# A change to a kernel

A Trainium2 kernel in raw Bass. Each change is traced through the code before it is run; then its result is given, and at the end why.

## The inputs

The reference program's inputs, by name, type and shape:

~~~text
x: float32 [16, 256, 512]
ctx_2048: float32 [16, 256, 512]
L0_attn_Wq: float32 [512, 1024]
L0_attn_Wk: float32 [512, 256]
L0_attn_Wv: float32 [512, 256]
L0_attn_Wo: float32 [1024, 512]
L0_attn_lambda_q1: float32 [32]
L0_attn_lambda_k1: float32 [32]
L0_attn_lambda_q2: float32 [32]
L0_attn_lambda_k2: float32 [32]
L0_attn_gn_w: float32 [1024]
L0_attn_gn_b: float32 [1024]
L0_xattn_QW: float32 [256, 256]
L0_xattn_Qb: float32 [256]
L0_xattn_KW: float32 [256, 256]
L0_xattn_Kb: float32 [256]
L0_xattn_VW: float32 [256, 256]
L0_xattn_Vb: float32 [256]
L0_ffn_router_w: float32 [64, 512]
L0_ffn_w1: float32 [64, 192, 512]
L0_ffn_v1: float32 [64, 192, 512]
L0_ffn_w2: float32 [64, 192, 512]
~~~

## The kernel

This version passes the check below. Parts that the changes do not touch are left out, as marked.

~~~python
import math
from contextlib import ExitStack
import numpy as np
import concourse.bass as bass
from concourse import mybir
FP32 = mybir.dt.float32
BF16 = mybir.dt.bfloat16
I32 = mybir.dt.int32
ALU = mybir.AluOpType
ACT = mybir.ActivationFunctionType
AX = mybir.AxisListType
P = 128
B, T, D = 16, 256, 512
H, KV, DH = 16, 4, 32
TT = T // P
KC = D // P
HD = 2 * DH
# ... lines 18 to 24 stand in the diff
ROW = D + EXPERTS
PAIRS = EXPERTS // 2
QUADS = PAIRS // 2
# ... lines 28 to 30 left out
SCALE = 1.0 / math.sqrt(DH)
MASKED = 1e30
STEPS = [0, 0, 10, 5, 9]
HALFWAY = [0, 0, 2, 3, 9]
SLOTS = 8
W13, W2A, W2B = 2 * KC * 2 * FF, 2 * D, D
# ... lines 37 to 46 stand in the diff
             ("wo_sb", [P, UNITS, D]), ("oT", [P, UNITS, T]),
             ("wx_sb", [P, 3, TT, T]), ("ct", [P, TT, D]), ("xn2", [P, TT, D]), ("qx", [P, 2, D])]
AT, SLAB = {}, 0
for _name, _shape in SLAB_PLAN:
    AT[_name] = SLAB
    SLAB += 4 * math.prod(_shape[1:])
SLOT_AT = [n * SLOT_BYTES for n in range(6)] + [AT["wo_sb"], AT["wx_sb"]]
assert AT["qT"] == 3 * SLOT_BYTES and AT["wo_sb"] == 6 * SLOT_BYTES and AT["wx_sb"] >= 7 * SLOT_BYTES
assert SLAB == AT["wx_sb"] + SLOT_BYTES
class Ring:
    def __init__(self, banks, names, before, lead, per, r):
        self.names, self.done, self.at = names, 0, {}
        before = dict(before)
        for n, name in enumerate(names):
            bank = banks[(lead + n) % len(banks)]
# ... lines 62 to 64 left out
    def __getitem__(self, name):
        bank, turn = self.at[name]
# ... lines 67 to 70 left out
        return self[name]
    def ended(self):
        assert self.done == len(self.names)
# ... lines 74 to 83 stand in the diff
        sums[0], sums[1] = ["gvar", "kx0", "kx1"], ["wo0", "wo1", "vx0", "route0", "route1"]
    for s in range(UNITS + 2):
        if s2 and 1 <= s <= UNITS:
# ... lines 87 to 94 stand in the diff
    def __init__(self, key, stages, used):
        self.key, self.stages, self.names = key, stages, turn_names(stages)
        self.before = [dict(u) for u in used[0]]
        self.lead = list(used[1])
        repeats = B - 3 if key == "loop" else 1
        for k, names in enumerate(self.names):
            banks = self.BANKS[k]
            assert key != "loop" or len(names) % len(banks) == 0
            for n in range(len(names)):
                bank = banks[(self.lead[k] + n) % len(banks)]
                used[0][k][bank] = used[0][k].get(bank, 0) + repeats
            used[1][k] = (self.lead[k] + repeats * len(names)) % len(banks)
    def at(self, r):
        r = r if self.key == "loop" else None
        return [Ring(self.BANKS[k], names, self.before[k], self.lead[k], len(names) // len(self.BANKS[k]), r)
                for k, names in enumerate(self.names)]
    def first(self, stage):
        return self.key == stage - 2
def all_rounds():
    used = ([{}, {}], [0, 0])
    stages = {-1: (1,), 0: (1, 2), 1: (1, 2, 3), "loop": (1, 2, 3, 4), B - 1: (2, 3, 4), B: (3, 4), B + 1: (4,)}
    return {key: Round(key, s, used) for key, s in stages.items()}
ROUNDS = all_rounds()
class Place:
    def __init__(self, nc, slab, base):
        self.nc, self.slab, self.base = nc, slab, base
# ... lines 121 to 127 stand in the diff
        stack.enter_context(nc.sbuf_tensor("slab", [P, SLAB // 4], FP32))
        place = Place(nc, SLAB, base)
        w_slot = [place.at(f"w_slot{n}", [P, WPAIR], at) for n, at in enumerate(SLOT_AT)]
        w_in = [[stack.enter_context(nc.semaphore(f"{name}_in{n}")) for n in range(SLOTS)] for name in ("w13", "w2")]
# ... lines 132 to 138 stand in the diff
    to = w_slot[k % SLOTS][:, 0:W13].rearrange("p (a n) -> p a n", a=2)
    sp.dma_start(to, wexp[k, 0:2].rearrange("a p n -> p a n")).then_inc(w_in[0][k % SLOTS], 16)
def load_output(sp, w_slot, wexp, w_in, k):
# ... lines 142 to 153 stand in the diff
    ident = tab[:, IDENT:IDENT + P]
    ident_b = sb("ident_b", [P, P], BF16)
    tri_b = sb("tri_b", [P, 2, P], BF16)
    average, spread = sb("average", [P, DH]), sb("spread", [P, P])
    gnw, gnb = sb("gnw", [P, UNITS]), sb("gnb", [P, UNITS])
    half = sb("half", [P, UNITS])
    prod, dots, lam, neglam = sb("prod", [P, 2, DH]), sb("dots", [P, 2]), sb("lam", [P, 2]), sb("neglam", [P, 1])
# ... lines 161 to 167 stand in the diff
    kx, vx = sb("kx", [P, 2, D]), sb("vx", [P, 4, T])
    pr, prT = sb("pr", [P, 4, D]), sb("prT", [P, 4, D])
    row = sb("row", [P, TT, ROW])
    rT = sb("rT", [P, KC, T])
    st6, mv, ve, rstd = sb("st6", [P, 6, 6]), sb("mv", [P, 6, 2]), sb("ve", [P, 6]), sb("rstd", [P, 6])
    low, den, rden = (sb(n, [P, 2, 8]) for n in ("low", "den", "rden"))
    cmul = sb("cmul", [P, 2, 4])
    go6, gmv = sb("go6", [P, UNITS, 6]), sb("gmv", [P, UNITS, 2])
# ... lines 176 to 180 left out
    consts_in, later_in = sem("consts_in"), sem("later_in")
    wqkv_in = [sem(f"wqkv_in{n}") for n in range(3)]
    made = sem("made")
    zeroed, spare_done = sem("zeroed"), sem("spare_done")
    lam_exp = sem("lam_exp")
    x_in, xT_in, ctx_in, x1_load = sem("x_in"), sem("xT_in"), sem("ctx_in"), sem("x1_load")
    averager = sem("averager")
    chunks_in, part_in, mean_in, centred = sem("chunks_in"), sem("part_in"), sem("mean_in"), sem("centred")
    full = {n: sem(f"bank{n}_full") for n in range(4, 8)}
# ... lines 190 to 196 stand in the diff
    gstat, gdev_in, groot, gdone = sem("gstat"), sem("gdev_in"), sem("groot"), [sem("gdone_first"), sem("gdone_later")]
    xmax, xnorm = sem("xmax"), sem("xnorm")
    row_in, rmax_in = sem("row_in"), sem("rmax_in")
    sorted_in = sem("sorted_in")
    out_done, row_done = sem("out_done"), sem("row_done")
    step = [None] + [sem(f"step{n}") for n in range(1, 5)]
    def begin(eng, ring, name):
        bank, turn = ring.next(name)
        eng.wait_ge(free[bank], turn)
        return psum[:, bank, :], full[bank]
    def filled(eng, ring, name):
        bank, turn = ring[name]
        eng.wait_ge(full[bank], turn)
        return psum[:, bank, :], free[bank]
    def emptied(eng, ring, name):
        bank, turn = ring[name]
        eng.wait_ge(free[bank], turn + 1)
    def rounds(fori, body, halves=False):
        loop = ROUNDS["loop"]
# ... lines 216 to 231 left out
    def _(sp):
        def rows_of(a, i):
            return a[bass.ds(i * T, T), :].rearrange("(t p) d -> p t d", p=P)
# ... lines 235 to 238 left out
        sp.dma_start(tab[:, :], tabs).then_inc(consts_in, 16)
        sp.dma_start(col[:, :], cols).then_inc(consts_in, 16)
        projection(1)
        sp.dma_start(xT[:, :, :], xturn[0]).then_inc(xT_in, 16)
        projection(2)
        sp.dma_start(xt[:, :, :], rows_of(x, 0)).then_inc(x_in, 16)
        for dst, src in ((wo_sb[:, :, :], wo), (wx_sb[:, :, :, :], wx), (wr_sb[:, :, :], wr)):
            sp.dma_start(dst, src).then_inc(later_in, 16)
        sp.dma_start(ct[:, :, :], rows_of(ctx, 0)).then_inc(ctx_in, 16)
# ... lines 248 to 250 left out
        def weights(n):
            load_hidden(sp, w_slot, wexp, w_in, n)
            load_output(sp, w_slot, wexp, w_in, n)
        def body(r, rd, more=True):
            turns, sums = rd.at(r)
            if 3 in rd.stages:
                b = r - 1
                if not rd.first(3):
# ... lines 259 to 261 left out
                    alone(sp)
                    bank, turn = turns["rT1"]
                    sp.wait_ge(full[bank], turn)
# ... lines 265 to 272 stand in the diff
                bank, turn = ROUNDS[B - 1].at(B - 1)[1][f"pv{UNITS - 1}"]
                sp.wait_ge(full[bank], turn)
                for n in range(3, 6):
                    weights(n)
                bank, turn = sums["wo1"]
                sp.wait_ge(full[bank], turn)
                weights(6)
                bank, turn = sums["vx1"]
                sp.wait_ge(full[bank], turn)
                weights(7)
            if 4 in rd.stages:
# ... lines 284 to 302 stand in the diff
                sp.dma_start(rows_of(out, r - 1), x1[:, :, :]).then_inc(out_done, 16)
        for r in range(-1, 2):
            body(r, ROUNDS[r])
# ... lines 306 to 310 left out
        sp.wait_ge(out_done, 16 * B)
        sp.wait_ge(row_done, 16 * B)
    @block.gpsimd
    def _(pool):
        nc.gpsimd.memset(average[:, :], 1.0 / D).then_inc(averager, 1)
        nc.gpsimd.memset(spread[:, :], 1.0 / DH).then_inc(averager, 1)
# ... lines 317 to 321 left out
        def body(r, rd, part="ab", more=True):
            turns, sums = rd.at(r)
            s1, s2, s3 = (n in rd.stages for n in (1, 2, 3))
            def root(later, b, n):
                k, per = 2 * later + n, (2 * TT if later else TT)
                pool.wait_ge(stats[later], b * per + (n + 1))
                alone(pool)
# ... lines 329 to 342 stand in the diff
                for t in range(TT):
                    for h in range(2):
                        s, k = slice(t * P, P + 2 * t * P), 4 * t + 2 * h
# ... lines 346 to 365 left out
            if s3:
                root(1, r - 1, 1)
            for s in range(2, UNITS):
# ... lines 369 to 382 stand in the diff
                nc.gpsimd.tensor_copy(v[:, :, :], v_next[:, :, :]).then_inc(v_in, 1)
        rounds(nc.gpsimd.Fori, body, halves=True)
    @block.scalar
    def _(act):
        def body(r, rd, part="ab", more=True):
            turns, sums = rd.at(r)
            s1, s2, s3, s4 = (n in rd.stages for n in (1, 2, 3, 4))
# ... lines 390 to 397 left out
                ins.then_inc(head_done[h], 1)
            def turned(j):
                for h in range(2):
# ... lines 401 to 409 stand in the diff
            def context_key(n):
                ps, freed = filled(act, sums, f"kx{n}")
                nc.scalar.activation(kx[:, n, :], ps, ACT.Identity, bias=col[:, KB + n:KB + n + 1]).then_inc(freed, 1)
            def query(n):
                ps, freed = filled(act, sums, f"qx{n}")
                nc.scalar.activation(qx[:, n, :], ps, ACT.Identity, bias=neg_qb[:, n:n + 1], scale=-1.0).then_inc(freed, 1)
            def context_weights(q):
# ... lines 417 to 419 left out
                bank, _ = sums[f"x{q}"]
                nc.scalar.activation(pr[:, q, :], psum[:, bank, :], ACT.Exp, bias=lowx[:, q:q + 1], scale=-1.0,
                                     accum_out=denx[:, q:q + 1]).then_inc(free[bank], 1)
            def route(t):
                act.wait_ge(rmax_in, (r - 2) * TT + (t + 1))
                bank, k = sums[f"route{t}"][0], 2 * TT + t
                nc.scalar.activation(pexp[:, t, :], psum[:, bank, 0:EXPERTS], ACT.Exp, bias=rnm[:, t:t + 1],
                                     scale=rstd[:, k:k + 1], accum_out=rden1[:, t:t + 1]).then_inc(free[bank], 1)
# ... lines 428 to 432 left out
            def unit(s, between=None):
                if s2 and s < UNITS:
                    exponentials(s, 1)
                if between:
                    between()
                if s2 and s + 1 < UNITS:
                    exponentials(s + 1, 0)
                if s2 and 1 <= s <= UNITS:
                    turned(s - 1)
# ... lines 442 to 444 left out
            def gap2():
                if s4:
                    act.wait_ge(sorted_in, (r - 2) * (2 * CAP // 8) + 1)
# ... lines 448 to 456 stand in the diff
                        context_weights(q)
            last = s3 and not s1 and not s2
            if "a" in part:
                if rd.key == -1:
                    for n in range(3):
                        act.wait_ge(chunks_in, n + 1)
                        nc.scalar.copy(part_sum[:, n % 2, :], psum[:, n % 2, :]).then_inc(part_in, 1)
                    act.wait_ge(made, 3)
# ... lines 465 to 468 left out
                if rd.key == 0:
                    ps, freed = filled(act, sums, "cpw")
                    nc.scalar.copy(part_sum[:, 0, 0:EXPERTS], ps[:, 0:EXPERTS]).then_inc(freed, 1)
# ... lines 472 to 481 left out
                    route(0)
                    route(1)
                unit(1)
# ... lines 485 to 491 stand in the diff
            if last:
                gap2()
# ... lines 494 to 503 stand in the diff
            if s2:
                exponentials(UNITS - 1, 1)
            if s3:
                halves(sums, "vx1", vx[:, 2:4, :])
            if s2:
                turned(UNITS - 2)
# ... lines 510 to 524 stand in the diff
        vec = nc.vector
        dve.wait_ge(consts_in, 16 * 2)
        vec.tensor_tensor(prod[:, 0, :], col[:, LAM:LAM + DH], col[:, LAM + DH:LAM + 2 * DH], ALU.mult)
        vec.tensor_tensor(prod[:, 1, :], col[:, LAM + 2 * DH:LAM + 3 * DH], col[:, LAM + 3 * DH:LAM + 4 * DH],
                          ALU.mult).then_inc(made, 1)
# ... lines 530 to 533 left out
        vec.tensor_copy(tri_b[:, :, :], tab[:, TRI:TRI + 2 * P].rearrange("p (a b) -> p a b", a=2)).then_inc(made, 1)
        dve.wait_ge(made, 2)
        vec.tensor_reduce(dots[:, :], prod[:, :, :], AX.X, ALU.add).then_inc(made, 1)
        vec.tensor_copy(keycol[:, :], tab[:, KEY0:KEY0 + TT]).then_inc(made, 1)
        def constants_later():
            dve.wait_ge(lam_exp, 1)
            vec.scalar_tensor_tensor(out=neglam[:, :], in0=lam[:, 1:2], scalar=LAMBDA_INIT, in1=lam[:, 0:1],
                                     op0=ALU.subtract, op1=ALU.subtract).then_inc(made, 1)
            dve.wait_ge(made, 5)
            dve.wait_ge(zeroed, 3)
        def body(r, rd, part="ab", more=True):
# ... lines 545 to 552 left out
            def measure(later, n, src, b):
                k = 2 * later + n
                vec.bn_stats(st6[:, k, :], src).then_inc(measured[later], 1)
                per = 2 * TT if later else TT
                dve.wait_ge(measured[later], b * per + (n + 1))
                alone(dve)
                vec.bn_aggr(mv[:, k, :], st6[:, k, :]).then_inc(stats[later], 1)
            def normalise(later, n, src, dst, b):
                k, per = 2 * later + n, (2 * TT if later else TT)
                dve.wait_ge(rooted[later], b * per + (n + 1))
                vec.tensor_scalar(dst, src, mv[:, k, 0:1], rstd[:, k:k + 1], ALU.subtract, ALU.mult).then_inc(normed[later], 1)
# ... lines 564 to 591 stand in the diff
                    at = 4 * t + 2 * h
                    ins = vec.tensor_reduce(low[:, j % 2, at:at + 2], psum[:, 2 * h:2 * h + 2, t * P:P + 2 * t * P],
                                            AX.X, ALU.min)
                ins.then_inc(head_low[h], 1)
            def reciprocals(j):
# ... lines 597 to 599 left out
                vec.tensor_scalar(cmul[:, j % 2, :], rd_[:, :, 1], neglam[:, 0:1], None, ALU.mult).then_inc(share_in, 1)
# ... lines 601 to 610 left out
            def collected(j):
                ps, freed = filled(dve, sums, f"pv{j}")
                vec.bn_stats(go6[:, j, :], ps[:, 0:T])
                vec.tensor_copy(oT[:, j, :], ps[:, 0:T]).then_inc(freed, 1)
            def unit(s):
                if s2 and s < UNITS:
                    lowest(s, 1)
                if s2 and 1 <= s <= UNITS:
                    difference(s - 1)
                if s2 and s + 1 < UNITS:
                    lowest(s + 1, 0)
                if s2 and 2 <= s < UNITS + 2:
                    collected(s - 2)
                if s2 and s < UNITS:
                    reciprocals(s)
# ... lines 626 to 673 left out
            def lowest_context(*queries):
                if s3:
                    for q in queries:
                        ps, _ = filled(dve, sums, f"x{q}")
                        vec.tensor_reduce(lowx[:, q:q + 1], ps, AX.X, ALU.min).then_inc(xmax, 1)
# ... lines 679 to 706 left out
            def first_half():
# ... lines 708 to 742 left out
                if s4:
                    for t in range(TT):
# ... lines 745 to 749 left out
                        vec.scalar_tensor_tensor(out=rnm[:, t:t + 1], in0=rmx[:, t:t + 1], scalar=-1.0, in1=rstd[:, k:k + 1],
                                                 op0=ALU.mult, op1=ALU.mult).then_inc(rmax_in, 1)
# ... lines 752 to 775 left out
            unit(2)
            if s3 and not last:
# ... lines 778 to 808 stand in the diff
            sort(*end)
            mixed(0)
# ... lines 811 to 818 left out
            unit(9)
            if s2:
# ... lines 821 to 832 stand in the diff
        rounds(nc.vector.Fori, body, halves=True)
        dve.wait_ge(sorted_in, B * (2 * CAP // 8) + 1)
    @block.tensor
    def _(pe):
        for n in range(4, 8):
            pe.sem_inc(free[n], 1)
        def mm(out_, lhsT, rhs, start, stop):
            return nc.tensor.matmul(out_, lhsT, rhs, start=start, stop=stop)
        def body(r, rd):
            turns, sums = rd.at(r)
            s1, s2, s3, s4 = (n in rd.stages for n in (1, 2, 3, 4))
            def turn(name, pieces):
                ps, done = begin(pe, turns, name)
                for n, piece in enumerate(pieces):
                    ins = nc.tensor.transpose(ps[:, n * P:(n + 1) * P], piece, ident)
                ins.then_inc(done, 1)
            def product(name, groups, n=BANK):
                ps, done = begin(pe, sums, name)
                for g, pairs in enumerate(groups):
                    for k, (lhsT, rhs) in enumerate(pairs):
                        ins = mm(ps[:, g * n:(g + 1) * n], lhsT, rhs, k == 0, k == len(pairs) - 1)
                ins.then_inc(done, 1)
            def scores(pairs):
# ... lines 856 to 862 left out
                for t in range(TT):
                    for j, q in maps:
# ... lines 865 to 867 left out
                        if t == 1:
                            ins.then_inc(head_full[q // 2], 1)
# ... lines 870 to 873 left out
            def weigh(j):
# ... lines 875 to 878 left out
                ps, done = begin(pe, sums, f"pv{j}")
                for k in range(TT):
                    for h in range(2):
                        g = 2 * (j // 4) + h
                        ins = nc.tensor.matmul(ps[h * HD:(h + 1) * HD, k * P:T], v[:, k, g * HD:(g + 1) * HD],
                                               diffT[:, j % 2, h, k * T:k * T + T - k * P], start=(k == 0), stop=(k == 1),
                                               skip_group_check=True)
# ... lines 886 to 899 stand in the diff
            def turn_weights(q):
                pe.wait_ge(xnorm, (r - 1) * 4 + (q + 1))
# ... lines 902 to 909 stand in the diff
                ps, done = begin(pe, sums, f"x{q}")
                mm(ps, qx[:, 0, q * P:(q + 1) * P], kx[:, 0, :], True, False)
                mm(ps, qx[:, 1, q * P:(q + 1) * P], kx[:, 1, :], False, True).then_inc(done, 1)
            heads = tab[:, HEADS:HEADS + P]
            def chunk_sums(n):
                pe.wait_ge(wqkv_in[n], 16)
                if n >= 2:
                    pe.wait_ge(part_in, n - 1)
                for c in range(KC):
                    ins = nc.tensor.matmul(psum[c * DH:(c + 1) * DH, n % 2, :], average[:, :], wqkv_sb[:, c, n * BANK:(n + 1) * BANK],
                                           start=True, stop=True, skip_group_check=True)
                ins.then_inc(chunks_in, 1)
            def means(n):
                pe.wait_ge(part_in, n + 1)
                if n >= 2:
                    pe.wait_ge(centred, n - 1)
                mm(psum[:, 2 + n % 2, :], spread[:, :], part_sum[:, n % 2, :], True, True).then_inc(mean_in, 1)
            def visit(s):
# ... lines 928 to 933 stand in the diff
                    weigh(j)
            def late(s):
                if s2 and 1 <= s <= UNITS:
                    turn_difference(s - 1)
            def turn_result():
                for t in range(TT):
                    pe.wait_ge(measured[1], (r - 2) * (2 * TT) + (TT + t + 1))
# ... lines 941 to 991 left out
            def turn_keys():
                pe.wait_ge(row_in, r - 1)
                ps, done = begin(pe, turns, "keyT")
# ... lines 995 to 997 left out
                ins.then_inc(done, 1)
            visit(2)
            collect(0)
            if s4 and not last:
# ... lines 1002 to 1015 stand in the diff
                for n in range(2):
                    product(f"qx{n}", [[(wx_sb[:, 0, t, n * P:(n + 1) * P], xn2[:, t, :]) for t in range(TT)]])
            if last:
                turn_keys()
# ... lines 1020 to 1026 stand in the diff
                    emptied(pe, sums, name)
                context_scores(0)
                context_scores(1)
# ... lines 1030 to 1044 stand in the diff
                turn_weights(0)
                turn_weights(1)
            collect(5)
            if s3:
                context_v(1)
            late(7)
            if s3:
# ... lines 1052 to 1064 stand in the diff
                emptied(pe, sums, "vx0")
                emptied(pe, sums, "vx1")
# ... lines 1067 to 1086 stand in the diff
                ring.ended()
        rounds(nc.tensor.Fori, body)
    block_context.__exit__(None, None, None)
def experts(nc, st, psum, wexp, out, table, toks, found, tab, w_slot, w_in):
    def sb(name, shape, dt=FP32):
        return st.enter_context(nc.sbuf_tensor(name, shape, dt))
    def sem(name):
        return st.enter_context(nc.semaphore(name))
# ... lines 1095 to 1376 left out
def constants():
    tabs = np.zeros((P, TAB), np.float32)
    tabs[:, IDENT:IDENT + P] = np.eye(P)
    tri = np.where(np.arange(P)[None, :] > np.arange(P)[:, None] % HD, MASKED, 0.0)
    tabs[:, TRI:TRI + 2 * P] = np.tile(tri, (1, 2))
# ... lines 1382 to 1394 stand in the diff
    tabs[1:EXPERTS:2, SPARE:SPARE + CAP] += P
    for n in range(2):
        tabs[:, SPCOL + n] = TOKENS + n * P + np.arange(P)
    return tabs
def chunks(w):
    return np.ascontiguousarray(w.reshape(-1, P, w.shape[-1]).transpose(1, 0, 2))
def kernel(x, ctx_2048, L0_attn_Wq, L0_attn_Wk, L0_attn_Wv, L0_attn_Wo, L0_attn_lambda_q1, L0_attn_lambda_k1,
# ... lines 1402 to 1405 left out
    heads = np.array([[4 * (2 * (j // 4) + h) + j % 4 for h in range(2)] for j in range(UNITS)]).reshape(-1)
    pairs = np.concatenate([np.arange(0, DH, 2), np.arange(1, DH, 2)])
    inner = np.concatenate([i * DH + pairs for i in range(2)])
    q_cols = (heads[:, None] * HD + inner[None, :]).reshape(-1)
    k_cols = (np.arange(KV)[:, None] * HD + inner[None, :]).reshape(-1)
# ... lines 1411 to 1415 left out
    cols = np.concatenate([columns(a["L0_attn_gn_w"][o_rows]), columns(a["L0_attn_gn_b"][o_rows]),
# ... lines 1417 to 1423 left out
    wexp = np.concatenate([w13.reshape(PAIRS, P, W13), w2a.reshape(PAIRS, P, W2A), w2b.reshape(PAIRS, P, W2B)], axis=2)
    wexp = wexp.reshape(PAIRS, P, 3, THIRD).transpose(0, 2, 1, 3)
    arrays = {
# ... lines 1427 to 1433 stand in the diff
        "cols": cols,
        "tabs": constants(),
        "wexp": wexp,
    }
    arrays = {k: np.ascontiguousarray(v) for k, v in arrays.items()}
    nc = bacc.Bacc("TRN2", target_bir_lowering=False, num_devices=1)
    args = [nc.dram_tensor(k, v.shape, FP32, kind="ExternalInput").ap() for k, v in arrays.items()]
# ... lines 1441 to 1446 stand in the diff
~~~

## The check

Each version is built for the chip and then run in the instruction-level simulator with its race detector on. The run must end, and the outputs must be finite and agree with the reference within bounds. A version can fail by a data race, a semaphore race, a deadlock, NaN or inf, wrong values, a read of memory that it has not written, or a refusal by the build. The simulator fills memory that was never written with NaN and refuses most reads of bytes that still belong to an earlier tile.

## Change 1, to the kernel above

~~~diff
--- before.py
+++ after.py
@@ -18,7 +18,8 @@
 UNITS = H // 2
 NQK = 2 * H * DH + 2 * KV * DH
 NQKV = NQK + KV * HD
-ROPE_PARTS = [(0, 512), (512, 512), (1024, 256)]
+BLOCKS = 5
+OTHER = [d ^ DH // 2 for d in range(DH)]
 BANK = 512
 EXPERTS, TOPK, FF, CAP = 64, 8, 192, 64
 TOKENS = B * T
@@ -37,10 +38,10 @@
 WPAIR = W13 + W2A + W2B
 THIRD = WPAIR // 3
 SLOT_BYTES = WPAIR * 4
-IDENT, TRI, HEADS, COS, SIN, KEY0, SPARE, SPCOL, TAB = 0, 128, 384, 512, 640, 768, 770, 834, 836
+IDENT, TRI, HEADS, COS, SIN, KEY0, SPARE, SPCOL, TAB = 0, 128, 384, 512, 768, 1024, 1026, 1090, 1092
 GW, GB, QB, KB, VB, LAM, COLS = 0, 8, 16, 18, 20, 22, 150
 SLAB_PLAN = [("wqkv_sb", [P, KC, NQKV]), ("xt", [P, TT, D]), ("part", [P, 2, BANK]), ("xT", [P, KC, T]),
-             ("rope1", [P, 2, BANK]), ("rope2", [P, 2, BANK]), ("qk", [P, TT, NQK]),
+             ("rope1", [P, 2, 2, T]), ("rope2", [P, 2, 2, T]), ("rope_k", [P, 2, 2, T]), ("rbc", [P, T]), ("cosr", [P, T]), ("sinr", [P, T]), ("gap", [P, 768]),
              ("qT", [P, UNITS, T]), ("kT", [P, 2, T]), ("ex", [P, 2, 4, 3 * P]), ("diff", [P, 2, 2, 3 * P]),
              ("diffT", [P, 2, 2, 3 * P]), ("spare", [P, 2048]), ("v", [P, TT, KV * HD]), ("v_next", [P, TT, KV * HD]),
              ("pad", [P, 2048]),
@@ -74,10 +75,10 @@
 def turn_names(stages):
     s1, s2, s3, s4 = (n in stages for n in (1, 2, 3, 4))
     last = s3 and not s1 and not s2
-    turns = [["rT0", "rT1"] * s4, [], ["keyT"] * s4, [], [], [], [], ["pT0", "pT1"] * s3, [], ["qT3"] * s1]
-    sums = [["gvar", "kx0", "kx1", "vx0"] * s3, ["route0", "route1"] * s4 + ["wo0", "wo1"] * s3, ["qa0", "qb0"] * s1,
-            ["kv0"] * s1 + ["qx0", "qx1"] * s3, ["qa1"] * s1 + ["x0", "x1"] * s3, ["qb1"] * s1 + ["x2", "x3"] * s3,
-            ["kv1"] * s1, ["vx1"] * s3, ["h0"] * s3, ["gmean"] * s2 + ["h1"] * s3]
+    turns = [["rT0", "rT1"] * s4, [], ["keyT"] * s4, [], [], [], [], ["pT0", "pT1"] * s3, [], ["gmean"] * s2]
+    sums = [["gvar", "kx0", "kx1", "vx0"] * s3, ["route0", "route1"] * s4 + ["wo0", "wo1"] * s3, ["v0", "rp4"] * s1,
+            ["rp0"] * s1 + ["qx0", "qx1"] * s3, ["rp1"] * s1 + ["x0", "x1"] * s3, ["rp2"] * s1 + ["x2"] * s3,
+            ["v1"] * s1 + ["x3"] * s3, ["vx1"] * s3, ["h0"] * s3, ["rp3"] * s1 + ["h1"] * s3]
     if stages == (1, 2):
         sums[0] = ["cpw", "cmw"]
     if last:
@@ -87,8 +88,7 @@
             turns[s] += [f"dT{s - 1}{h}" for h in range(2)]
         if s2 and 2 <= s:
             sums[s] = [f"pv{s - 2}"] + sums[s]
-    turns[UNITS - 1] += ["pT2", "pT3"] * s3 + ["kT", "qT0"] * s1
-    turns[UNITS] += ["qT1", "qT2"] * s1
+    turns[UNITS - 1] += ["pT2", "pT3"] * s3
     return sum(turns, []), sum(sums, [])
 class Round:
     BANKS = ([4, 5], [6, 7])
@@ -121,7 +121,7 @@
     def at(self, name, shape, offset):
         assert offset + 4 * math.prod(shape[1:]) <= self.slab, name
         return self.nc.alloc_sbuf_tensor_at(name, shape, FP32, offset=self.base + offset)
-def build(nc, x, xturn, ctx, wqkv, wo, wx, wr, cols, tabs, wexp, out, table, toks):
+def build(nc, x, xturn, ctx, wqkv, wo, wx, wr, cols, tabs, wexp, out, table, toks, factors):
     with ExitStack() as stack:
         psum = stack.enter_context(nc.psum_tensor("psum", [P, 8, BANK], FP32))
         base = (nc.sbuf_base + 31) // 32 * 32
@@ -132,7 +132,7 @@
         found = stack.enter_context(nc.sbuf_tensor("found", [EXPERTS, CAP], FP32))
         tab = stack.enter_context(nc.sbuf_tensor("tab", [P, TAB], FP32))
         with ExitStack() as st:
-            attention(nc, st, psum, place, x, xturn, ctx, wqkv, wo, wx, wr, cols, tabs, wexp, out, table, found, tab, w_slot, w_in)
+            attention(nc, st, psum, place, x, xturn, ctx, wqkv, wo, wx, wr, cols, tabs, wexp, out, table, factors, found, tab, w_slot, w_in)
         with ExitStack() as st:
             experts(nc, st, psum, wexp, out, table, toks, found, tab, w_slot, w_in)
 def load_hidden(sp, w_slot, wexp, w_in, k):
@@ -142,12 +142,12 @@
     sp.dma_start(w_slot[k % SLOTS][:, W13:WPAIR], wexp[k, 2]).then_inc(w_in[1][k % SLOTS], 16)
 def alone(eng):
     eng.nop(nofuse=True)
-def attention(nc, st, psum, place, x, xturn, ctx, wqkv, wo, wx, wr, cols, tabs, wexp, out, table, found, tab, w_slot, w_in):
+def attention(nc, st, psum, place, x, xturn, ctx, wqkv, wo, wx, wr, cols, tabs, wexp, out, table, factors, found, tab, w_slot, w_in):
     def sb(name, shape, dt=FP32):
         return st.enter_context(nc.sbuf_tensor(name, shape, dt))
     def sem(name):
         return st.enter_context(nc.semaphore(name))
-    slab = {name: place.at(name, shape, AT[name]) for name, shape in SLAB_PLAN if name not in ("pad", "spare")}
+    slab = {name: place.at(name, shape, AT[name]) for name, shape in SLAB_PLAN if name not in ("pad", "spare", "gap")}
     wqkv_sb, wo_sb, wx_sb = slab["wqkv_sb"], slab["wo_sb"], slab["wx_sb"]
     wr_sb = sb("wr_sb", [P, KC, EXPERTS])
     col = sb("col", [P, COLS])
@@ -161,7 +161,8 @@
     keycol, neg_qb = sb("keycol", [P, TT]), sb("neg_qb", [P, 2])
     keys = sb("keys", [EXPERTS, CAP + T])
     xt, ct, xn2, xT, part_sum = (slab[n] for n in ("xt", "ct", "xn2", "xT", "part"))
-    rope1, rope2, qk, qT, kT = (slab[n] for n in ("rope1", "rope2", "qk", "qT", "kT"))
+    rope1, rope2, rope_k, qT, kT = (slab[n] for n in ("rope1", "rope2", "rope_k", "qT", "kT"))
+    rbc, cosr, sinr = (slab[n] for n in ("rbc", "cosr", "sinr"))
     v, v_next, ex, diff, diffT = (slab[n] for n in ("v", "v_next", "ex", "diff", "diffT"))
     oT, qx = slab["oT"], slab["qx"]
     x1 = sb("x1", [P, TT, D])
@@ -190,7 +191,9 @@
     free = {n: sem(f"bank{n}_free") for n in range(4, 8)}
     measured, stats, ve_in, rooted, normed = ([sem(f"{n}_{m}") for m in ("first", "later")]
                                               for n in ("measured", "stats", "ve_in", "rooted", "normed"))
-    k_roped, rope_sum = sem("k_roped"), sem("rope_sum")
+    rope_sum, tabled = sem("rope_sum"), sem("tabled")
+    factors_out, factors_in = sem("factors_out"), sem("factors_in")
+    sine_in, k_shuffled = sem("sine_in"), sem("k_shuffled")
     v_in = sem("v_in")
     head_full, head_low, head_done = ([sem(f"head{h}_{n}") for h in range(2)] for n in ("full", "low", "done"))
     share_in, shared, diff_in = sem("share_in"), sem("shared"), sem("diff_in")
@@ -265,8 +268,7 @@
                     alone(sp)
                 sp.dma_start(x1[:, :, :], rows_of(x, b)).then_inc(x1_load, 16)
             if rd.key == B - 1:
-                bank, turn = ROUNDS["loop"].at(B - 2)[0]["qT3"]
-                sp.wait_ge(full[bank], turn)
+                sp.wait_ge(rope_sum, BLOCKS * B)
                 for n in range(3):
                     weights(n)
             if rd.key == B:
@@ -284,19 +286,28 @@
                 sp.wait_ge(row_in, r - 1)
                 alone(sp)
                 sp.dma_start(rows_of(table, r - 2), row[:, :, :]).then_inc(row_done, 16)
-            if 1 in rd.stages and more:
-                sp.wait_ge(measured[0], TT * (r + 2))
+            if 1 in rd.stages:
+                sp.wait_ge(rooted[0], TT * (r + 2))
                 alone(sp)
-                sp.dma_start(xt[:, :, :], rows_of(x, r + 2)).then_inc(x_in, 16)
-                bank, turn = sums["kv1"]
-                sp.wait_ge(full[bank], turn)
+                if rd.key != -1:
+                    sp.wait_ge(tabled, r + 1)
+                    alone(sp)
+                sp.dma_start(factors[0, :].rearrange("(t p) -> p t", p=P), rstd[:, 0:TT], allow_slow_non_contiguous=True).then_inc(factors_out, 16)
+                sp.wait_ge(factors_out, 16 * (r + 2))
                 alone(sp)
-                sp.dma_start(xT[:, :, :], xturn[bass.ds(r + 2, 1), :, :, :].rearrange("o p c t -> (o p) c t")).then_inc(xT_in, 16)
+                sp.dma_start(rbc[:, :], factors.broadcast_to([P, T])).then_inc(factors_in, 16)
+                if more:
+                    sp.dma_start(xt[:, :, :], rows_of(x, r + 2)).then_inc(x_in, 16)
             if 3 in rd.stages and 2 in rd.stages:
                 bank, turn = sums["vx1"]
                 sp.wait_ge(full[bank], turn)
                 alone(sp)
                 sp.dma_start(ct[:, :, :], rows_of(ctx, r)).then_inc(ctx_in, 16)
+            if 1 in rd.stages and more:
+                bank, turn = sums["rp3"]
+                sp.wait_ge(full[bank], turn)
+                alone(sp)
+                sp.dma_start(xT[:, :, :], xturn[bass.ds(r + 2, 1), :, :, :].rearrange("o p c t -> (o p) c t")).then_inc(xT_in, 16)
             if 3 in rd.stages:
                 emptied(sp, sums, "h1")
                 alone(sp)
@@ -329,14 +340,25 @@
                 nc.gpsimd.tensor_scalar(ve[:, k:k + 1], mv[:, k, 1:2], EPS, None, ALU.add).then_inc(ve_in[later], 1)
                 pool.wait_ge(ve_in[later], b * per + (n + 1))
                 nc.gpsimd.tensor_tensor(rstd[:, k:k + 1], ve[:, k:k + 1], half[:, 0:1], ALU.pow).then_inc(rooted[later], 1)
-            def rope(k):
-                lo, n = ROPE_PARTS[k % 3]
-                if k % 3 < 2:
-                    emptied(pool, sums, ("qa", "qb")[k % 3] + str(k // 3))
+            def rope(m):
+                emptied(pool, sums, f"rp{m}")
+                alone(pool)
+                if m < 4:
+                    a, b, to = rope1[:, m % 2, :, :], rope2[:, m % 2, :, :], qT[:, 2 * m:2 * m + 2, :]
+                    nc.gpsimd.tensor_tensor(b, b, sinr[:, :].unsqueeze(1).broadcast_to([P, 2, T]), ALU.mult).then_inc(sine_in, 1)
+                    pool.wait_ge(sine_in, (r + 1) * 4 + (m + 1))
+                    alone(pool)
                 else:
-                    pool.wait_ge(k_roped, (r + 1) * TT + (k // 3 + 1))
-                nc.gpsimd.tensor_tensor(qk[:, k // 3, lo:lo + n], rope1[:, k % 2, 0:n], rope2[:, k % 2, 0:n],
-                                        ALU.add).then_inc(rope_sum, 1)
+                    a, b, to = rope_k[:, 0, :, :], rope_k[:, 1, :, :], kT[:, :, :]
+                if s2:
+                    pool.wait_ge(head_full[1], (r * UNITS + (2 * m + 2 if m < 4 else UNITS)) * 2)
+                    alone(pool)
+                nc.gpsimd.tensor_tensor(to, a, b, ALU.add).then_inc(rope_sum, 1)
+            def tables():
+                pool.wait_ge(factors_in, 16 * (r + 2))
+                alone(pool)
+                nc.gpsimd.tensor_tensor(cosr[:, :], tab[:, COS:COS + T], rbc[:, :], ALU.mult)
+                nc.gpsimd.tensor_tensor(sinr[:, :], tab[:, SIN:SIN + T], rbc[:, :], ALU.mult).then_inc(tabled, 1)
             def shares(j):
                 pool.wait_ge(share_in, r * UNITS + (j + 1))
                 alone(pool)
@@ -369,14 +391,19 @@
                 if s2:
                     shares(s)
                 if s1:
-                    for k in {2: [0, 1], 3: [2], 4: [3], 5: [4], 6: [5]}.get(s, []):
+                    if s == 2:
+                        tables()
+                    for k in {3: [0], 4: [1], 5: [2], 6: [4]}.get(s, []):
                         rope(k)
             if s3:
                 root(1, r - 1, 2)
+            if s1:
+                rope(3)
+            if s3:
                 root(1, r - 1, 3)
             if s1:
-                emptied(pool, sums, "kv0")
-                emptied(pool, sums, "kv1")
+                emptied(pool, sums, "v0")
+                emptied(pool, sums, "v1")
                 if s2:
                     filled(pool, sums, f"pv{UNITS - 1}")
                 alone(pool)
@@ -401,9 +428,9 @@
                     ps, freed = filled(act, turns, f"dT{j}{h}")
                     nc.scalar.copy(diffT[:, j % 2, h, :], ps[:, 0:3 * P]).then_inc(freed, 1)
             def value(t):
-                ps, freed = filled(act, sums, f"kv{t}")
-                act.wait_ge(k_roped, (r + 1) * TT + (t + 1))
-                nc.scalar.activation(v_next[:, t, :], ps[:, 256:512], ACT.Identity, scale=rstd[:, t:t + 1]).then_inc(freed, 1)
+                ps, freed = filled(act, sums, f"v{t}")
+                act.wait_ge(rooted[0], (r + 1) * TT + (t + 1))
+                nc.scalar.activation(v_next[:, t, :], ps[:, 0:KV * HD], ACT.Identity, scale=rstd[:, t:t + 1]).then_inc(freed, 1)
             def halves(ring, name, dst):
                 ps, freed = filled(act, ring, name)
                 nc.scalar.copy(dst, ps.rearrange("p (a b) -> p a b", a=dst.shape[1])).then_inc(freed, 1)
@@ -448,9 +475,6 @@
                     ps, freed = filled(act, turns, "keyT")
                     alone(act)
                     nc.scalar.copy(keys[:, CAP:CAP + T], ps[0:EXPERTS, 0:T]).then_inc(freed, 1)
-            def gap3():
-                if s1:
-                    value(0)
             def weights(*queries):
                 if s3:
                     for q in queries:
@@ -485,7 +509,9 @@
             if "b" not in part:
                 return
             unit(2, None if last else gap2)
-            unit(3, gap3)
+            if s1:
+                value(0)
+            unit(3)
             if s3:
                 query(0)
                 query(1)
@@ -494,10 +520,11 @@
             unit(4)
             weights(0, 1)
             unit(5)
-            weights(2, 3)
+            weights(2)
             unit(6)
             if s1:
                 value(1)
+            weights(3)
             if s3:
                 for q in range(2):
                     halves(turns, f"pT{q}", prT[:, :, q * P:(q + 1) * P])
@@ -510,15 +537,9 @@
             if s3:
                 for q in range(2, 4):
                     halves(turns, f"pT{q}", prT[:, :, q * P:(q + 1) * P])
-            if s1:
-                halves(turns, "kT", kT[:, :, :])
-                halves(turns, "qT0", qT[:, 0:2, :])
             unit(UNITS)
             if s1:
-                halves(turns, "qT1", qT[:, 2:4, :])
                 exponentials(UNITS, 0)
-                halves(turns, "qT2", qT[:, 4:6, :])
-                halves(turns, "qT3", qT[:, 6:8, :])
         rounds(nc.scalar.Fori, body, halves=True)
     @block.vector
     def _(dve):
@@ -564,28 +585,31 @@
             def halves(ring, name, dst):
                 ps, freed = filled(dve, ring, name)
                 vec.tensor_copy(dst, ps.rearrange("p (a b) -> p a b", a=dst.shape[1])).then_inc(freed, 1)
-            def rope(k):
-                t, part = divmod(k, 3)
-                ps, freed = filled(dve, sums, ("qa", "qb", "kv")[part] + str(t))
-                if k >= 2:
-                    dve.wait_ge(rope_sum, (r + 1) * (3 * TT) + (k - 1))
-                n = ROPE_PARTS[part][1]
-                g, h = n // DH, DH // 2
-                src = ps[:, 0:n].rearrange("p (g d) -> p g d", d=DH)
-                a = rope1[:, k % 2, 0:n].rearrange("p (g d) -> p g d", d=DH)
-                b = rope2[:, k % 2, 0:n].rearrange("p (g d) -> p g d", d=DH)
-                at = (2 * (part == 2) + t) * DH
-                cos, sin = tab[:, COS + at:COS + at + DH], tab[:, SIN + at:SIN + at + DH]
-                dve.wait_ge(rooted[0], (r + 1) * TT + (t + 1))
+            def rope(m):
+                if m == 4:
+                    dve.wait_ge(tabled, r + 2)
+                    alone(dve)
+                    if rd.key != -1:
+                        dve.wait_ge(rope_sum, (r + 1) * BLOCKS)
+                        alone(dve)
+                elif m >= 2:
+                    dve.wait_ge(rope_sum, (r + 1) * BLOCKS + (m - 1))
+                    alone(dve)
+                ps, freed = filled(dve, sums, f"rp{m}")
                 alone(dve)
-                scale = rstd[:, t:t + 1]
-                vec.scalar_tensor_tensor(out=b[:, :, 0:h], in0=src[:, :, h:DH], scalar=scale, op0=ALU.mult, op1=ALU.mult,
-                                         in1=sin[:, 0:h].unsqueeze(1).broadcast_to([P, g, h]))
-                vec.scalar_tensor_tensor(out=b[:, :, h:DH], in0=src[:, :, 0:h], scalar=scale, op0=ALU.mult, op1=ALU.mult,
-                                         in1=sin[:, h:DH].unsqueeze(1).broadcast_to([P, g, h]))
-                ins = vec.scalar_tensor_tensor(out=a, in0=src, scalar=scale, op0=ALU.mult, op1=ALU.mult,
-                                               in1=cos.unsqueeze(1).broadcast_to([P, g, DH]))
-                ins.then_inc(freed if part < 2 else k_roped, 1)
+                src, cos = ps.rearrange("p (u t) -> p u t", u=2), cosr[:, :].unsqueeze(1).broadcast_to([P, 2, T])
+                if m == 4:
+                    sin = sinr[:, :].unsqueeze(1).broadcast_to([P, 2, T])
+                    vec.stream_shuffle(rope_k[:, 1, :, :], src, OTHER)
+                    vec.scalar_tensor_tensor(out=rope_k[:, 0, :, :], in0=src, scalar=-SCALE, op0=ALU.mult, op1=ALU.mult,
+                                             in1=cos).then_inc(k_shuffled, 1)
+                    dve.wait_ge(k_shuffled, r + 2)
+                    alone(dve)
+                    vec.scalar_tensor_tensor(out=rope_k[:, 1, :, :], in0=rope_k[:, 1, :, :], scalar=-SCALE, op0=ALU.mult,
+                                             op1=ALU.mult, in1=sin).then_inc(freed, 1)
+                else:
+                    vec.stream_shuffle(rope2[:, m % 2, :, :], src, OTHER)
+                    vec.tensor_tensor(rope1[:, m % 2, :, :], src, cos, ALU.mult).then_inc(freed, 1)
             def lowest(j, h):
                 dve.wait_ge(head_full[h], (r * UNITS + (j + 1)) * 2)
                 for t in range(TT):
@@ -778,31 +802,29 @@
                 for t in range(TT):
                     normalise(1, t, x1[:, t, :], xn2[:, t, :], r - 1)
             if s1:
+                rope(4)
+            unit(3)
+            if s1:
                 rope(0)
-                rope(1)
-            unit(3)
-            if s1:
-                rope(2)
             sort(*early)
             unit(4)
             if s1:
-                rope(3)
+                rope(1)
             sort(*fourth)
             lowest_context(0, 1)
             unit(5)
             if s1:
-                rope(4)
+                rope(2)
             sort(*middle)
-            lowest_context(2, 3)
+            lowest_context(2)
             if last:
                 normal_weights(0)
             unit(6)
+            lowest_context(3)
             if s3 and not last:
                 normal_weights(0)
             if s3:
                 normal_weights(1)
-            if s1:
-                rope(5)
             unit(7)
             sort(*late)
             unit(8)
@@ -821,12 +843,14 @@
                 emptied(dve, sums, f"pv{UNITS - 1}")
                 alone(dve)
                 vec.bn_aggr(gmv[:, UNITS - 1, :], go6[:, UNITS - 1, :]).then_inc(gstat, 1)
-                ps, freed = filled(dve, sums, "gmean")
+                ps, freed = filled(dve, turns, "gmean")
                 vec.tensor_copy(gm[:, :], ps[:, 0:UNITS]).then_inc(freed, 1)
-                emptied(dve, sums, "gmean")
+                emptied(dve, turns, "gmean")
                 after(2, vec.tensor_tensor(gdev[:, :], gmv[:, :, 0], gm[:, :], ALU.subtract))
                 after(2, vec.tensor_tensor(gsq[:, :], gdev[:, :], gdev[:, :], ALU.mult))
                 vec.tensor_tensor(gdev[:, :], gsq[:, :], gmv[:, :, 1], ALU.add).then_inc(gdev_in, 1)
+            if s1:
+                rope(3)
             mixed(1)
             for n in rd.stages:
                 assert steps[n] == STEPS[n], (n, steps)
@@ -886,14 +910,15 @@
                 ins.then_inc(done, 1)
             def output(t):
                 product(f"wo{t}", [[(oT[:, j, t * P:(t + 1) * P], wo_sb[:, j, :]) for j in range(UNITS)]])
-            def qkv(t, part):
-                if rd.first(1) and t == 0:
-                    if part < 2:
-                        chunk_sums(part + 1)
-                        means(part + 1)
-                    pe.wait_ge(centred, part + 1)
-                product(("qa", "qb", "kv")[part] + str(t),
-                        [[(xT[:, c, t * P:(t + 1) * P], wqkv_sb[:, c, part * BANK:(part + 1) * BANK]) for c in range(KC)]])
+            def centred_by(n):
+                if rd.first(1):
+                    pe.wait_ge(centred, n)
+            def value(t):
+                product(f"v{t}", [[(xT[:, c, t * P:(t + 1) * P], wqkv_sb[:, c, 0:KV * HD]) for c in range(KC)]], KV * HD)
+            def rotary(b):
+                at = (KV * HD if b == 4 else BANK + 2 * P * b)
+                product(f"rp{b}", [[(wqkv_sb[:, c, at + u * P:at + (u + 1) * P], xT[:, c, :]) for c in range(KC)]
+                                   for u in range(2)], T)
             def context_v(n):
                 product(f"vx{n}", [[(ct[:, t, lt * P:(lt + 1) * P], wx_sb[:, 2, t, :]) for t in range(TT)]
                                    for lt in (2 * n, 2 * n + 1)], T)
@@ -902,8 +927,6 @@
                 turn(f"pT{q}", [pr[:, q, k * P:(k + 1) * P] for k in range(4)])
             def mixed(n):
                 product(f"h{n}", [[(vx[:, k, n * P:(n + 1) * P], prT[:, k, :]) for k in range(4)]])
-            def turn_queries(n):
-                turn(f"qT{n}", [qk[:, t, j * P:(j + 1) * P] for j in (2 * n, 2 * n + 1) for t in range(TT)])
             def context_k(n):
                 product(f"kx{n}", [[(wx_sb[:, 1, t, n * P:(n + 1) * P], ct[:, t, :]) for t in range(TT)]])
             def context_scores(q):
@@ -928,6 +951,9 @@
                 if s2:
                     pe.wait_ge(head_done[0], r * UNITS + (s + 1))
                     alone(pe)
+                    if s == 5:
+                        pe.wait_ge(rope_sum, (r + 1) * BLOCKS)
+                        alone(pe)
                     scores([(s, 1), (s + 1, 0)] if s + 1 < UNITS else [(s, 1)])
             def collect(j):
                 if s2:
@@ -1002,14 +1028,23 @@
                 turn_keys()
             if s1:
                 pe.wait_ge(xT_in, (r + 2) * 16)
-                qkv(0, 0)
+                alone(pe)
+                if rd.first(1):
+                    chunk_sums(1)
+                    means(1)
+                centred_by(1)
+                value(0)
             late(2)
             if s1:
-                qkv(0, 1)
+                if rd.first(1):
+                    chunk_sums(2)
+                    means(2)
+                rotary(4)
             visit(3)
             collect(1)
             if s1:
-                qkv(0, 2)
+                centred_by(2)
+                rotary(0)
             late(3)
             if s3:
                 pe.wait_ge(normed[1], (r - 1) * (2 * TT) + TT)
@@ -1020,7 +1055,7 @@
             visit(4)
             collect(2)
             if s1:
-                qkv(1, 0)
+                rotary(1)
             late(4)
             if s3:
                 for name in ("qx0", "qx1"):
@@ -1030,15 +1065,17 @@
             visit(5)
             collect(3)
             if s1:
-                qkv(1, 1)
+                centred_by(3)
+                rotary(2)
             late(5)
             if s3:
                 context_scores(2)
-                context_scores(3)
             visit(6)
             collect(4)
             if s1:
-                qkv(1, 2)
+                value(1)
+            if s3:
+                context_scores(3)
             late(6)
             visit(7)
             if s3:
@@ -1052,13 +1089,6 @@
                 turn_weights(2)
                 turn_weights(3)
             collect(6)
-            if s1:
-                if rd.key == -1:
-                    pe.wait_ge(consts_in, 16 * 2)
-                    pe.wait_ge(made, 2)
-                pe.wait_ge(rope_sum, (r + 2) * (3 * TT))
-                turn("kT", [qk[:, t, (UNITS + g) * P:(UNITS + g + 1) * P] for g in range(2) for t in range(TT)])
-                turn_queries(0)
             if s3:
                 emptied(pe, turns, "pT2")
                 emptied(pe, turns, "pT3")
@@ -1067,20 +1097,23 @@
                 mixed(0)
             late(8)
             if s1:
-                emptied(pe, turns, "kT")
-                emptied(pe, turns, "qT0")
+                if rd.key == -1:
+                    pe.wait_ge(consts_in, 16 * 2)
+                    pe.wait_ge(made, 2)
+                pe.wait_ge(rope_sum, (r + 1) * BLOCKS + 4)
+                alone(pe)
                 if s2:
                     pe.wait_ge(head_done[0], r * UNITS + UNITS)
                     alone(pe)
                 scores([(0, 0)])
-                turn_queries(1)
             collect(7)
             if s1:
-                turn_queries(2)
-                turn_queries(3)
+                rotary(3)
             if s2:
                 pe.wait_ge(gstat, r + 1)
-                product("gmean", [[(heads, gmv[:, :, 0])]], UNITS)
+                alone(pe)
+                ps, done = begin(pe, turns, "gmean")
+                mm(ps[:, 0:UNITS], heads, gmv[:, :, 0], True, True).then_inc(done, 1)
             if s3:
                 mixed(1)
             for ring in (turns, sums):
@@ -1382,13 +1415,9 @@
     tabs[:, HEADS:HEADS + P] = np.kron(np.eye(P // HD), np.full((HD, HD), 1.0 / HD))
     inv = (1.0 / np.float32(10000.0) ** (np.arange(0, DH, 2, dtype=np.float32) / np.float32(DH))).astype(np.float32)
     angle = (np.arange(T, dtype=np.float32)[:, None] * inv[None, :]).astype(np.float32).astype(np.float64)
+    tabs[:, COS:COS + T] = np.tile(np.cos(angle).T, (2 * P // DH, 1))
+    tabs[:, SIN:SIN + T] = np.tile(np.concatenate([-np.sin(angle).T, np.sin(angle).T]), (P // DH, 1))
     for t in range(TT):
-        a = angle[t * P:(t + 1) * P]
-        cos, sin = np.concatenate([np.cos(a), np.cos(a)], 1), np.concatenate([-np.sin(a), np.sin(a)], 1)
-        for n, by in enumerate((1.0, -SCALE)):
-            at = (n * TT + t) * DH
-            tabs[:, COS + at:COS + at + DH] = by * cos
-            tabs[:, SIN + at:SIN + at + DH] = by * sin
         tabs[:, KEY0 + t] = TOKENS - B * (t * P + np.arange(P))
     tabs[:, SPARE:SPARE + CAP] = TOKENS + np.arange(CAP)
     tabs[PAIRS:EXPERTS, SPARE:SPARE + CAP] += CAP
@@ -1427,7 +1456,7 @@
         "x": np.asarray(x).reshape(TOKENS, D),
         "xturn": np.asarray(x).reshape(B, T, KC, P).transpose(0, 3, 2, 1),
         "ctx": np.asarray(ctx_2048).reshape(TOKENS, D),
-        "wqkv": chunks(np.concatenate([a["L0_attn_Wq"][:, q_cols], a["L0_attn_Wk"][:, k_cols], a["L0_attn_Wv"]], 1)),
+        "wqkv": chunks(np.concatenate([a["L0_attn_Wv"], a["L0_attn_Wk"][:, k_cols], a["L0_attn_Wq"][:, q_cols]], 1)),
         "wo": chunks(a["L0_attn_Wo"][o_rows]),
         "wx": np.stack([chunks(a[f"L0_xattn_{n}W"].T) for n in "QKV"], 1),
         "wr": chunks(a["L0_ffn_router_w"].T),
@@ -1441,6 +1470,7 @@
     out = nc.dram_tensor("out", (TOKENS + SPARES, D), FP32, kind="ExternalOutput").ap()
     table = nc.dram_tensor("table", (TOKENS, ROW), FP32, kind="Internal").ap()
     toks = nc.dram_tensor("toks", (2, PAIRS * CAP), FP32, kind="Internal").ap()
-    build(nc, *args, out, table, toks)
+    factors = nc.dram_tensor("factors", (1, T), FP32, kind="Internal").ap()
+    build(nc, *args, out, table, toks, factors)
     r = run_bass_kernel_spmd(nc, [arrays], core_ids=[0])
     return r.results[0]["out"][:TOKENS].reshape(B, T, D)
~~~

### Trace

1. The hunks in order.
 - Constants: `ROPE_PARTS` goes, `BLOCKS`/`OTHER` come; `tab` grows 836→1092 columns; slab `qk` becomes `rope_k, rbc, cosr, sinr, gap`.
 - `turn_names`: new ring orders over banks 4/5 (turns) and 6/7 (sums).
 - `build`, `attention`: a DRAM `factors`, new views, semaphores `tabled, factors_out, factors_in, sine_in, k_shuffled`.
 - SP: weights wait on `rope_sum`; `rstd` goes to `factors`, then to `rbc`; `xT` load moves behind `rp3`.
 - Pool: `rope`, `tables`, their places. ACT: `value`, `weights` moved, q/k copies gone.
 - DVE: `rope` with `stream_shuffle`; its places; `gmean` moves to turns.
 - PE: `value`, `rotary`, centring waits, a `rope_sum` wait in `visit(5)`, earlier `scores([(0, 0)])`.
 - Host: transposed tables, `wqkv` as V, K, Q; `factors` tensor.

2. Space. NQK=1280, so `qk` was 2560 floats; new 1024+3·256+768=2560. `rope1`, `rope2` stay 1024 each. The first group is 6144+3·1024+2·1024+2560=13824=3·4608, so the assert on `qT` holds. `tab` adds 1 KiB per partition; the remaining total, `experts` included, cannot be formed.

3. Does PE follow the new rings? Loop sums: gvar kx0 kx1 vx0 route0 route1 wo0 wo1, pv0 v0 rp4, pv1 rp0 qx0 qx1, pv2 rp1 x0 x1, pv3 rp2 x2, pv4 v1 x3, pv5 vx1, pv6 h0, pv7 rp3 h1: 32 names, even. PE issues collect(0), value(0), rotary(4); collect(1), rotary(0), qx; and so on to collect(7), rotary(3), mixed(1): the same order. Turns: 2+1+16+4+1=24, even, with `gmean` after dT7. Matches.

4. Column layout. V is 0:256, K 256:512, Q 512:1536. `rotary(4)` starts at 256, `rotary(b)` at 512+256b. In round -1 chunk 0 needs centred 1 (`value(0)`, `rotary(4)`); rotary(0), (1) lie in chunk 1 with `centred_by(2)`; rotary(2), (3) in chunk 2 with `centred_by(3)`. `chunk_sums(2)` waits part_in 1 before reusing bank 0. The DVE centring lines are left out. Two T-wide groups fill one 512-column bank; the first group is complete before the second's start flag clears bits, which the Trainium skill's PSUM page says affects bits and not data.

5. Arithmetic. Partition is 64h+32i+d; the partner d^16 stays in its 32-partition block, and the XOR is its own inverse. `COS` tiles 16 rows 8 times, `SIN` tiles [-sin, sin] 4 times, giving 128 rows each. Output is src·cos + partner·sin, the former formula. K takes -SCALE on both terms, as the old tables did. `rbc[:, t·128+p]` is rstd[p,t], matching the columns of `xT`. The shuffle reads PSUM and writes fp32 to SBUF, which VectorE may do.

6. Factor path. Round r: SP waits rooted[0] ≥ 2(r+2); r=-1 gives 2, r=14 gives 32. Could the write overtake the former `rbc` read of `factors`? `tabled` ≥ r+1 means Pool had waited factors_in of round r-1. The read waits factors_out 16(r+2). `rstd[:, 0:2]` is rewritten next round only after x_in, stats; the `xt` load is issued after the factors_out wait, and ACT's reads are closed by Pool's `emptied(... "v1")`. `tab` is covered because DVE waited consts_in before giving stats.

7. `cosr`/`sinr`. Pool's `tables` rewrites them in round r. The last readers of round r-1 are DVE rope(3), closed by `emptied(pool, sums, "rp3")`, and Pool's own sine product, closed by sine_in. DVE's rope(4) waits tabled r+2 before reading. `cosr` carries no increment of its own, but it precedes `sinr` on Pool, whose queue the skill's PSUM page calls strict FIFO.
 Pool's rope(0) reads `sinr` which Pool wrote: `emptied` of rp0 follows DVE's tabled wait, so the path is closed.

8. Rope buffers. Pool order is 0,1,2,4,3. DVE m=2 waits base+1: rope(0) done, buffer 0 free. m=3 waits base+2: rope(1) done, buffer 1 free. m=4 waits the whole previous round, 5(r+1), which also frees buffers 0 and 1 for m=0,1. sine_in counts 4 per round in order 0..3. k_shuffled is 1 at r=-1 and r+2 afterwards, before the in-place product.

9. `qT`, `kT` overwritten while round r still scores? rope(m) waits head_full[1] ≥ 2(8r+2m+2): for m=2 that is unit 5 finished, and blocks 4,5 are written. rope(4) waits all eight units, then writes `kT`. Reads: `scores([(0, 0)])` waits base+4, so 0,1,2,4 are in; units 1 to 5 follow. Unit 6 is first read in visit(5) as `(s + 1, 0)`, exactly where `rope_sum` ≥ 5(r+1) is awaited, covering rope(3). At r=15 that is 80=5B.

10. Does Pool's wait at s=6 lock? It needs visit(7), which needs head_done for unit 7 from ACT unit(6), which needs DVE difference(5), hence shares(5), already issued. shares(7) is needed only by DVE unit(8). No cycle.
 rp0 needs rp4 freed: DVE rope(4) after unit(2), needing shares(2), tables, SP. SP's row_in wait is one PE's `turn_keys` also needs before visit(3), so it is met early.
 v1 needs x2 freed by ACT `weights(2)`, before unit(6); x3 needs pv4 from DVE unit(6); pv5 needs v1 by ACT; vx1 needs x3 by `weights(3)`. rp3 needs h0, freed by DVE mixed(0) before unit(9). `gmean` follows rotary(3) on PE while DVE rope(3) follows gmean; Pool's rope(3) sits after root 2 and before root 3, as DVE's mixed(0), rope(3), mixed(1). All progress.

11. `v_next` lost its `k_roped` ordering. Does ACT value(0) of r+1 race with Pool's copy of r? ACT reaches it after unit(2), whose `ex` reuse stands behind DVE difference(0) and Pool shares(0) of the new round, issued after the copy. Closed as far as printed lines show; the place of root(0) is left out.

12. End weights. Slots 0 to 2 cover wqkv through `sinr`. rope_sum 80 requires Pool rope(3), whose rp3 is the last stage-1 matmul; the skill's TensorE page has matmuls complete in order. `cosr`, `sinr`, `rope_k` readers are also done. `xT` reload waits rp3 full.

13. Weighing. No fault follows from the printed lines. The riskiest new access is the early overwrite of `qT`/`kT` against this round's scores, closed by `pool.wait_ge(head_full[1], ...)`, with the reader side closed by the base+4 wait before `scores([(0, 0)])` and, for `rope(3)`, by the `s == 5` wait. What remains is whether the builder takes `stream_shuffle` with three-dimensional PSUM input and the `factors` transfer, and the unseen centring lines. The forecast is that the version passes.

Verdict before the run: it passes the check (chance of passing: 77 in 100).

### Result

The version passed the check.

## Why change 1 passed

A near version failed with a data race:

~~~text
RaceCondition: Single-core race (core 0)
WRITE(rope1_61) without proper synchronization with prior op READ(rope1_61) which is DVE instruction #29, but this WRITE is only synchronized with DVE instructions through #28.
Prior Instruction I-2013 : DVE TensorScalarPtr out=[dt.float32@rope_k_63_set+512:[[1024, 128], [1, 512]]] in=[dt.float32@rope1_61_set:[[1024, 128], [1, 512]], -0.17677669529663687, dt.float32@sinr_66_set:[[256, 128], [0, 2], [1, 256]]] op0=AluOpType.mult reverse0=False op1=AluOpType.mult reverse1=False apply_transpose=False is_tensor_scalar_addr=False is_scalar_tensor_tensor=True is_tensor_tensor_scan=False negate_second_output=False  update:S[bank7_free]++1
[cut]
~~~

From that version to this one:

~~~diff
--- before.py
+++ after.py
@@ -601,10 +601,10 @@
                 if m == 4:
                     sin = sinr[:, :].unsqueeze(1).broadcast_to([P, 2, T])
-                    vec.stream_shuffle(rope1[:, 0, :, :], src, OTHER)
+                    vec.stream_shuffle(rope_k[:, 1, :, :], src, OTHER)
                     vec.scalar_tensor_tensor(out=rope_k[:, 0, :, :], in0=src, scalar=-SCALE, op0=ALU.mult, op1=ALU.mult,
                                              in1=cos).then_inc(k_shuffled, 1)
                     dve.wait_ge(k_shuffled, r + 2)
                     alone(dve)
-                    vec.scalar_tensor_tensor(out=rope_k[:, 1, :, :], in0=rope1[:, 0, :, :], scalar=-SCALE, op0=ALU.mult,
+                    vec.scalar_tensor_tensor(out=rope_k[:, 1, :, :], in0=rope_k[:, 1, :, :], scalar=-SCALE, op0=ALU.mult,
                                              op1=ALU.mult, in1=sin).then_inc(freed, 1)
                 else:
~~~

The easiest place to break is the key block on the vector engine. `rope(4)` keeps its shuffled copy in `rope_k[:, 1, :, :]`, which no other block writes. The wait on `k_shuffled` orders shuffle and in-place product. The next `rope(4)` waits `rope_sum` ≥ 5(r+1), so the pool's read is over.

The near version put that copy in `rope1[:, 0, :, :]`, which `rope(0)` overwrites. The message names the reader: the product from `rope1` by -0.1767… and `sinr`, DVE #29, updating `bank7_free`. The write is synchronized only through #28, likely the cosine product carrying `k_shuffled`. The write is not printed; likely it is `rope(0)`'s product in round -1. There `unit(3)` has no stage-2 work, and the sums ring is v0, rp4, rp0: banks 6, 7, 6. So rp0's fill waits for v0's release, not rp4's. With stage 2, pv1 stands between, rp4 and rp0 share a bank, and `filled` on rp0 implies that round's counterpart of #29 finished.

The rule comes from the message: a vector-engine overwrite needs a wait or an explicit drain that covers the earlier reader, even on the same engine. The passing `rope(0)` still writes `rope1[:, 0]`, but `rope(4)` no longer reads it. Whether the near order harms a chip was not run.

The trace in hindsight. The forecast was right. Step 8 held: the `k_shuffled` wait stands before the in-place product, and `rope_sum` at 5(r+1) before `rope_k` is reused. It did not note that `rope_k` as scratch is what spares `rope(0)` a wait.

Step 10 is false for round -1: "rp0 needs rp4 freed". There rp4 is on bank 7 and rp0 on bank 6, so rp0 needs v0 freed; the statement holds from round 0 on.

Steps 4, 10 and 11 leaned on left-out lines: the centring, the row path, the place of `root(0)`. The pass settles in the simulator step 13's doubts about `stream_shuffle` from PSUM, the `factors` transfer and centring. Step 13's `qT`/`kT` waits were sound but are not what the near run tests.

To carry over. When a scratch buffer is shared between blocks on one engine, check in the first, thinnest round that some wait covers the last reader before the next write; a bank turn that orders them in full rounds may fall on the other bank there.
